# A change to a kernel

A Trainium2 kernel in raw Bass. Each change is traced through the code before it is run; then its result is given, and at the end why.

## The inputs

The reference program's inputs, by name, type and shape:

~~~text
x: float32 [12500, 96]
src: int32 [200000]
dst: int32 [200000]
edge_attr_32: float32 [200000, 32]
L1_gnn_W1_msg: float32 [96, 96]
L1_gnn_W1_edge: float32 [32, 96]
L1_gnn_W1_root: float32 [96, 96]
L1_gnn_b1: float32 [96]
L1_gnn_W2_msg: float32 [96, 96]
L1_gnn_W2_edge: float32 [32, 96]
L1_gnn_W2_root: float32 [96, 96]
L1_gnn_b2: float32 [96]
~~~

## The kernel

This version passes the check below. Parts that the changes do not touch are left out, as marked.

~~~python
from contextlib import ExitStack
import numpy as np
import concourse.bass as bass
from concourse import mybir
F32 = mybir.dt.float32
BF16 = mybir.dt.bfloat16
I32 = mybir.dt.int32
U32 = mybir.dt.uint32
ALU = mybir.AluOpType
ACT = mybir.ActivationFunctionType
AXIS = mybir.AxisListType
P = 128
N, D = 12500, 96
E, DE = 200000, 32
GRP = 4
GROUPS = -(-E // (P * GRP))
COLS = GROUPS * GRP
SLOTS = P * COLS
RING = 8
UNIT = 4
HOTS = 4
SCANS = 4
SWEEPS = -(-GROUPS // RING)
LAST = GROUPS - (SWEEPS - 1) * RING
W = GRP * P
TILES = -(-N // P)
LEFT = N - (TILES - 1) * P
CHUNK = 7
CHUNKS = TILES // CHUNK
NPAD = P * TILES
X = D + 2
WIDE = NPAD + P
BIG = float(np.finfo(np.float32).max)
EPS = 1e-5
SLOPE = 0.01
ROUNDS = 4
ARENA = 10112
BANK = 512
PREP_START = 3
PREP_ALL = 13
PREP_MAX = 17
assert CHUNK * CHUNKS == TILES and CHUNKS % 2 == 0 and RING == 2 * UNIT and UNIT < LAST < RING
assert 6 * COLS <= TILES * D and N < NPAD
def known(q):
    return isinstance(q, int)
def after(q, n):
    return q >= n if known(q) else True
def pipeline(engine, body, lag):
    first = 2 + lag + (2 + lag) % 2
    pairs = (CHUNKS - first - 1) // 2
# ... lines 51 to 57 left out
def has(k, lag):
    return 0 <= k - lag < CHUNKS if known(k) else True
def gnn(nc, x, srcs, cur, prev, nxt, cur_r, prev_r, eat, wm1, we1, wr1, b1, wm2, we2, wr2, b2, out):
    with ExitStack() as ctx:
        def sb(name, shape, dt=F32):
            return ctx.enter_context(nc.sbuf_tensor(name, shape, dt))
        def sem(name):
            return ctx.enter_context(nc.semaphore(name))
        def sems(name, of, slots=0):
            one = (lambda n: [sem(f"{n}_slot{s}") for s in range(slots)]) if slots else sem
            return {k: one(f"{name}_{k}") for k in of}
        flags = nc.dram_tensor("flags", (SLOTS,), F32).ap()
        tables = [nc.dram_tensor(f"table{r}", (NPAD, D), F32).ap() for r in range(ROUNDS)]
        comp = sb("comp", [X, WIDE])
# ... lines 72 to 74 left out
        cur_i, prev_i, next_i = (part[k].bitcast(I32) for k in range(3))
        hi_i, relf = prev_i, part[1]
        node1, startf, endf = part[3:6]
        row_cur, row_prev, row_flag = part[0].bitcast(I32), part[1].bitcast(I32), part[2]
        src_sb = sb("src_sb", [P, COLS], U32)
        meta = sb("meta", [P, 3, COLS], BF16)
        start_b = sb("start_b", [P, COLS], BF16)
        base = sb("base", [1, COLS], I32)
        node_base = sb("node_base", [1, TILES], I32)
        base_f = sb("base_f", [1, TILES])
        counts = sb("counts", [1, TILES])
        rows = sb("rows", [P, RING, GRP, X])
        arena = sb("arena", [P, ARENA])
        def carve(at, shape, dt=F32, parts=P):
            n = int(np.prod(shape[1:]))
            w = n if dt == F32 else n // 2
            v = arena[0:parts, at:at + w]
            v = v if dt == F32 else v.bitcast(dt)
            names = "abcd"[:len(shape) - 1]
            if len(names) > 1:
                v = v.rearrange(f"p ({' '.join(names)}) -> p {' '.join(names)}",
                                **{c: m for c, m in zip(names, shape[1:])})
            return v, at + w
        hot, at = carve(0, [P, HOTS, GRP, P])
        tile_hot, at2 = carve(at, [P, HOTS, GRP, TILES], BF16)
        fe, at = carve(at, [P, 2, UNIT * W])
        run, at = carve(at, [D, SCANS, W], parts=D)
        runT, at = carve(at, [P, SCANS, GRP, D])
        assert max(at, at2) <= ARENA
        win_c, at = carve(0, [P, 2, CHUNK, X])
        spread_c, at = carve(at, [P, 2, CHUNK, P])
        hbuf, at = carve(at, [P, 2, CHUNK, D])
        nout, at = carve(at, [P, 2, CHUNK, D])
        hT, at = carve(at, [D + 1, 2, CHUNK * P], parts=D + 1)
        tmp, at = carve(at, [P, CHUNK, D])
        win_f, at = carve(at, [X, 2, CHUNK, P], parts=X)
# ... lines 111 to 114 left out
        tile_at = sb("tile_at", [P, TILES])
        stats = sb("stats", [P, 2, CHUNK, 6])
        mv = sb("mv", [P, 2, CHUNK, 2])
        std = sb("std", [P, 2, CHUNK])
        rstd = sb("rstd", [P, 2, CHUNK])
        nbias = sb("nbias", [P, 2, CHUNK])
        eps = sb("eps", [P, 1])
        ident = sb("ident", [P, P])
        ident_b = sb("ident_b", [P, P], BF16)
        upto_b = sb("upto_b", [P, P], BF16)
        ones_b = sb("ones_b", [P, 1], BF16)
        iota_0 = sb("iota_0", [P, P])
        iota_1 = sb("iota_1", [P, P])
        iota_b = sb("iota_b", [P, P], BF16)
        wcat = sb("wcat", [D + 1, 2, 2 * D])
        we = sb("we", [P, 2, D])
        ps = ctx.enter_context(nc.psum_tensor("ps", [P, 8 * BANK], F32))
        WIN, ROWS, RUNT, COUNT = 0, 2 * BANK, 6 * BANK, 2 * BANK
        TRANS, PROD = 2 * BANK, 4 * BANK
        SPREAD = {0: (4 * BANK, 6 * BANK), 1: (0, 0), 2: (0, 0), 3: (4 * BANK, 6 * BANK)}
        LAG_SPREAD = {0: 1, 1: 0, 2: 0, 3: 1}
        LAG_PROD = {1: 2, 2: 2}
        LAGS = {0: 1, 1: 3, 2: 3, 3: 1}
        POOL_HOTS = {0: 2, 1: 7, 2: 5, 3: 4}
        rounds, sums, maxima, projected = range(ROUNDS), (0, 1), (2, 3), (1, 2)
# ... lines 140 to 142 left out
        const, xpad = sem("constants_made"), sem("x_padding_made")
        pool_go, dve_go = sem("pool_goes_on"), sem("dve_goes_on")
        prep, dveinit, cleared = sem("prep_steps"), sem("dve_init"), sem("comp_cleared")
        ranked = sem("ranks_in_psum")
        landed = {r: [sem(f"rows_landed_{r}_slot{k}") for k in range(RING)] for r in rounds}
        fe_in = sems("flags_and_edge_features_in", maxima, 2)
        ids_ready = sem("node_ids_in_rows")
        hot_ready, picked = sems("onehots_ready", rounds), sems("window_ready", rounds)
        folded = sems("window_in_comp", rounds)
        tile_ready, counted = sem("tile_onehots_ready"), sem("segments_counted")
        count_steps = sem("count_steps")
        rows_ps, scanned = sems("rows_in_psum", maxima), sems("scanned", maxima)
        runT_ps, runT_sb = sems("running_transposed", maxima), sems("running_in_sbuf", maxima)
        wins = sems("windows_copied", rounds)
        win_ps, win_sb = sems("windows_transposed", rounds), sems("windows_in_sbuf", rounds)
        spread_1h, spread_ps = sems("spread_onehots_of_pool", rounds), sems("nodes_in_psum", rounds)
        spread_1h_dve = sems("spread_onehots_of_dve", [r for r in rounds if POOL_HOTS[r] < CHUNK])
        rel_ready, stepA = sems("node_rel_ready", rounds), sems("node_steps", rounds)
# ... lines 161 to 163 left out
        prod, root_sb = sems("products_ready", projected), sems("root_ready", projected)
# ... lines 165 to 167 left out
        STEPS = {0: 4, 1: 2, 2: 2, 3: 3}
        READ = {0: 3, 1: 1, 2: 1, 3: 1}
        def table_view(t, q):
            return t[bass.ds(q * (CHUNK * P), CHUNK * P), :].rearrange("(t p) d -> p t d", p=P)
        def chunk(buffer, q):
            return buffer[:, bass.ds(q * (CHUNK * D), CHUNK * D)].rearrange("p (t d) -> p t d", t=CHUNK)
        def sweeps(engine, body):
            body(0, RING)
            with engine.Fori(1, SWEEPS - 1) as i:
                body(i, RING)
            body(SWEEPS - 1, LAST)
        def numbers(engine, ap):
            return nc.values_load_multi_w_load_instructions(
                ap, engines=[engine], min_val=0, max_val=NPAD,
                skip_runtime_bounds_check_because="ranks are below the count of nodes")[1]
        block = ctx.enter_context(nc.Block())
        @block.sync
        def _(sp):
            sp.wait_ge(xpad, 1)
            def load_x(g):
                t0, t1 = 2 * CHUNK * g, min(2 * CHUNK * (g + 1), TILES - 1)
                sp.dma_start(xs[:, t0 * D:t1 * D].rearrange("p (t d) -> p t d", d=D),
                             x[t0 * P:t1 * P, :].rearrange("(t p) d -> p t d", p=P)).then_inc(s_x[g], 16)
                if t1 == TILES - 1:
                    sp.dma_start(xs[0:LEFT, t1 * D:], x[t1 * P:N, :]).then_inc(s_x[g], 16)
# ... lines 193 to 206 left out
            def store_table(r):
                with sp.Fori(0, CHUNKS // 2) as i:
                    for s in range(2):
                        if r == 0:
                            sp.wait_ge(stepA[0], (i * 2 + s) * STEPS[0] + READ[0])
                        else:
                            sp.wait_ge(out_sb[r], i * 2 + (s + 1))
                        sp.dma_start(table_view(tables[r + 1], i * 2 + s), nout[:, s]).then_inc(tstored[r + 1][s], 16)
            def load_units(r):
                def unit(i, u, n):
                    if after(i, 1):
                        sp.wait_ge(scanned[r], i * RING + (u * UNIT - UNIT))
                    at = bass.ds(i * (RING * W) + u * UNIT * W, n * W)
                    sp.dma_start(fe[0:D, u, 0:n * W],
                                 flags[at].rearrange("(a n) -> a n", a=1).to_broadcast([D, n * W])).then_inc(fe_in[r][u], 16)
                    sp.dma_start(fe[D:P, u, 0:n * W], eat[:, at]).then_inc(fe_in[r][u], 16)
# ... lines 223 to 242 left out
            with sp.Fori(0, CHUNKS - 1) as q:
                sp.wait_ge(stepA[3], q * STEPS[3] + STEPS[3])
                sp.dma_start(table_view(out, q), chunk(xs, q)).then_inc(out_stored, 16)
            sp.wait_ge(stepA[3], CHUNKS * STEPS[3])
            t0 = TILES - CHUNK
            sp.dma_start(out[t0 * P:(TILES - 1) * P, :].rearrange("(t p) d -> p t d", p=P),
                         xs[:, t0 * D:(TILES - 1) * D].rearrange("p (t d) -> p t d", d=D)).then_inc(out_stored, 16)
            sp.dma_start(out[(TILES - 1) * P:N, :], xs[0:LEFT, (TILES - 1) * D:]).then_inc(out_stored, 16)
            sp.wait_ge(out_stored, 16 * (CHUNKS + 1))
        @block.gpsimd
        def _(pool):
            pool.memset(ident[:], 0.0).then_inc(const, 1)
            pool.memset(ident_b[:], 0.0).then_inc(const, 1)
            pool.memset(upto_b[:], 1.0).then_inc(const, 1)
            pool.memset(ones_b[:], 1.0).then_inc(const, 1)
            pool.wait_ge(const, 4)
            for eye in (ident, ident_b):
                pool.affine_select(out=eye[:], in_=eye[:], compare_op=ALU.not_equal, fill=1.0, base=0,
                                   pattern=[[-1, P]], channel_multiplier=1).then_inc(const, 1)
            pool.affine_select(out=upto_b[:], in_=upto_b[:], compare_op=ALU.is_ge, fill=0.0, base=0,
                               pattern=[[1, P]], channel_multiplier=-1).then_inc(const, 1)
            pool.wait_ge(const, 7)
            pool.affine_select(out=upto_b[:], in_=upto_b[:], compare_op=ALU.is_gt, fill=0.0, base=0,
                               pattern=[[0, P]], channel_multiplier=1).then_inc(const, 1)
            for to, w, step, first in ((iota_0, P, 1, 0), (iota_1, P, 1, 1), (iota_b, P, 1, 0), (tile_at, TILES, P, 0)):
                pool.iota(to[:], pattern=[[step, w]], base=first, channel_multiplier=0,
                          allow_small_or_imprecise_dtypes=True).then_inc(const, 1)
            pool.memset(comp[:], 0.0).then_inc(cleared, 1)
            pool.wait_ge(s_src, 16)
            for r in range(ROUNDS):
                for s in range(2):
                    pool.wait_ge(tstored[r][s], 16 * (CHUNKS // 2))
                used = picked[r] if r in sums else rows_ps[r]
                for g in range(GROUPS):
                    if g >= RING:
                        pool.wait_ge(used, g - RING + 1)
                    for j in range(GRP):
                        c = g * GRP + j
                        pool.indirect_dma_start(rows[:, g % RING, j, 0:D], None, tables[r][:, :],
                                                bass.IndirectOffsetOnAxis(src_sb[:, c:c + 1], 0)
                                                ).then_inc(landed[r][g % RING], 16)
                pool.wait_ge(folded[r], COLS)
                def spread(k, s):
                    if not has(k, 0):
                        return
                    pool.wait_ge(rel_ready[r], k + 1)
                    if after(k, 2):
                        pool.wait_ge(spread_ps[r], k - 1)
                    pool.sem_inc(pool_go, 1)
                    for j in range(POOL_HOTS[r]):
                        pool.tensor_scalar(spread_c[:, s, j, :], iota_1[:, :], rel_c[:, s, j:j + 1],
                                           None, ALU.is_equal).then_inc(spread_1h[r], 1)
                pipeline(pool, spread, 0)
        @block.scalar
        def _(act):
# ... lines 298 to 303 left out
            def deviation(k, q, s):
                act.wait_ge(aggr_done[k], q * CHUNK + CHUNK)
                if after(q, 2):
                    act.wait_ge(rstd_done[k], q - 1)
                act.activation(std[:, s], mv[:, s, :, 1], ACT.Sqrt, bias=eps[:, 0:1]).then_inc(std_done[k], 1)
            def norm(k, q, s):
                act.wait_ge(nbias_done[k], q + 1)
                if after(q, 2):
                    if k == 0:
                        act.wait_ge(tstored[0][s], (q // 2) * 16)
                    else:
                        act.wait_ge(ht_ps[1], q - 1)
                for j in range(CHUNK):
                    m = act.activation(hbuf[:, s, j, :], xs[:, bass.ds(q * (CHUNK * D) + j * D, D)], ACT.Relu,
                                       bias=nbias[:, s, j:j + 1], scale=rstd[:, s, j:j + 1])
                m.then_inc(normed[k], 1)
            for q in range(CHUNKS + 1):
                if q < CHUNKS:
                    deviation(0, q, q % 2)
                if q:
                    norm(0, q - 1, (q - 1) % 2)
            for r in range(ROUNDS):
                def stage_ids(i, n):
                    for j in range(n):
                        g = i * RING + j
                        if after(i, 1):
                            act.wait_ge(picked[0], g - (RING - 1))
                        act.copy(rows[:, j, :, D + 1], node1[:, bass.ds(i * (RING * GRP) + j * GRP, GRP)]
                                 ).then_inc(ids_ready, 1)
                def copy_running(g, slot):
                    act.wait_ge(runT_ps[r], g + 1)
                    if after(g, SCANS):
                        act.wait_ge(picked[r], g - (SCANS - 1))
                    act.copy(runT[:, slot % SCANS].rearrange("p k d -> p (k d)"),
                             ps[:, RUNT + slot % 2 * BANK:RUNT + slot % 2 * BANK + GRP * D]).then_inc(runT_sb[r], 1)
                def windows(g, slot):
                    act.wait_ge(picked[r], g + 1)
                    for j, at in enumerate(numbers(act.engine, base[0:1, bass.ds(g * GRP, GRP)])):
                        if not (known(g) and g == 0 and j == 0):
                            act.wait_ge(folded[r], g * GRP + j)
                        act.copy(comp[0:D, bass.ds(at, P)], ps[0:D, WIN + slot % 2 * BANK + j * P:WIN + slot % 2 * BANK + (j + 1) * P]
                                 ).then_inc(folded[r], 1)
                def extract(i, n):
                    for j in range(n):
                        g = i * RING + j
                        if after(g, 1):
                            copy_running(g - 1, j - 1)
                        if after(g, 2):
                            windows(g - 2, j - 2)
                if r == 0:
                    act.wait_ge(prep, PREP_ALL)
                    sweeps(act, stage_ids)
                elif r in maxima:
                    sweeps(act, extract)
                    copy_running(GROUPS - 1, LAST - 1)
                    windows(GROUPS - 2, LAST - 2)
                    windows(GROUPS - 1, LAST - 1)
                act.wait_ge(folded[r], COLS)
                if r == 0:
                    act.wait_ge(count_steps, 4)
                def windows_of(k, s):
                    w = X if r == 0 else D
                    starts = numbers(act.engine, node_base[0:1, bass.ds(k * CHUNK, CHUNK)])
                    if after(k, 2):
                        act.wait_ge(win_ps[r], k - 1)
                    for j, at in enumerate(starts):
                        act.copy(win_f[0:w, s, j, :], comp[0:w, bass.ds(at, P)]).then_inc(wins[r], 1)
                def stage_rel(k, s):
                    if after(k, 2):
                        act.wait_ge(spread_1h[r], (k - 1) * POOL_HOTS[r])
                        if r in spread_1h_dve:
                            act.wait_ge(spread_1h_dve[r], (k - 1) * (CHUNK - POOL_HOTS[r]))
                    act.copy(rel_c[:, s], node_rel[:, bass.ds(k * CHUNK, CHUNK)]).then_inc(rel_ready[r], 1)
                def nodes(k, s):
                    if known(k) and k == 0:
                        if r:
                            stage_rel(0, 0)
                        windows_of(0, 0)
                    if has(k, 0):
                        act.wait_ge(win_ps[r], k + 1)
                        if after(k, 2):
                            act.wait_ge(spread_ps[r], k - 1)
                        w = X if r == 0 else D
                        act.copy(win_c[:, s, :, 0:w], ps[:, 0:CHUNK * P].rearrange("p (t c) -> p t c", c=P)[:, :, 0:w]
                                 ).then_inc(win_sb[r], 1)
                    if r in projected and has(k, LAG_PROD[r] + 1):
                        q, qs = k - LAG_PROD[r] - 1, (s + LAG_PROD[r] + 1) % 2
                        act.wait_ge(prod[r], q + 1)
                        if after(q, 2):
                            act.wait_ge(tstored[r + 1][qs], (q - qs) * 8)
                        pv = ps[:, PROD:PROD + CHUNK * 256].rearrange("p (t c) -> p t c", c=256)
                        act.copy(nout[:, qs], pv[:, :, 0:D]).then_inc(out_sb[r], 1)
                        rv = pv[:, :, D:2 * D]
                        if known(q) and q == CHUNKS - 1:
                            act.wait_ge(prod[r], CHUNKS + 1)
                            rv = ps[:, SPREAD[r][qs]:SPREAD[r][qs] + CHUNK * P].rearrange("p (t c) -> p t c", c=P)[:, :, 0:D]
                        act.copy(chunk(root, q), rv).then_inc(root_sb[r], 1)
                    if r == 1 and has(k, 1):
                        deviation(1, k - 1, 1 - s)
                    if not known(k) or k + 1 < CHUNKS:
                        if r:
                            stage_rel(k + 1, 1 - s)
                        windows_of(k + 1, 1 - s)
                    if r == 1 and has(k, 1):
                        norm(1, k - 1, 1 - s)
                pipeline(act, nodes, LAGS[r])
        @block.tensor
        def _(pe):
            pe.wait_ge(const, 12)
            pe.wait_ge(prep, PREP_START)
            for a in range(0, COLS, BANK):
                b = min(a + BANK, COLS)
                pe.matmul(ps[:, a:b], upto_b[:, :], start_b[:, a:b], start=True, stop=True)
            for a in range(0, COLS, BANK):
                b = min(a + BANK, COLS)
                m = pe.matmul(ps[0:1, 4 * BANK + a:4 * BANK + b], ones_b[:, :], start_b[:, a:b], start=True, stop=True)
            m.then_inc(ranked, 1)
            for r in range(ROUNDS):
                def sum_windows(i, n):
                    w = X if r == 0 else D
                    for j in range(n):
                        g = i * RING + j
                        pe.wait_ge(hot_ready[r], g + 1)
                        if r == 0:
                            pe.wait_ge(ids_ready, g + 1)
                        pe.wait_ge(landed[r][j], i * (16 * GRP) + 16 * GRP)
                        if after(g, 2):
                            pe.wait_ge(folded[r], g * GRP - GRP)
                        at = WIN + j % 2 * BANK
                        for k in range(GRP):
                            m = pe.matmul(ps[0:w, at + k * P:at + (k + 1) * P], rows[:, j, k, 0:w], hot[:, j % HOTS, k, :],
                                          start=True, stop=True)
                        m.then_inc(picked[r], 1)
                        if r == 0:
                            pe.wait_ge(tile_ready, g + 1)
                            last = known(g) and g == GROUPS - 1
                            pe.matmul(ps[0:1, COUNT:COUNT + GRP * TILES], ones_b[:, :],
                                      tile_hot[:, j % HOTS].rearrange("p k t -> p (k t)"),
                                      start=(known(g) and g == 0), stop=last, skip_group_check=True).then_inc(counted, 1)
                def rows_of(i, g, slot):
                    u, q = slot // UNIT, slot % UNIT
                    if q == 0:
                        pe.wait_ge(fe_in[r][u], i * 32 + 32)
                    pe.wait_ge(landed[r][slot], i * (16 * GRP) + 16 * GRP)
                    if after(g, 2):
                        pe.wait_ge(scanned[r], g - 1)
                    at = ROWS + slot % 2 * BANK
                    pe.matmul(ps[0:D, at:at + W], we[D:P, r - 2, :], fe[D:P, u, q * W:(q + 1) * W], start=True, stop=False)
                    for k in range(GRP):
                        m = pe.matmul(ps[0:D, at + k * P:at + (k + 1) * P], rows[:, slot, k, 0:D], ident[:, :],
                                      start=False, stop=(k == GRP - 1))
                    m.then_inc(rows_ps[r], 1)
                def back(g, slot):
                    pe.wait_ge(scanned[r], g + 1)
                    if after(g, 2):
                        pe.wait_ge(runT_sb[r], g - 1)
                    for k in range(GRP):
                        at = RUNT + slot % 2 * BANK + k * D
                        m = pe.transpose(ps[:, at:at + D], run[:, slot % SCANS, k * P:(k + 1) * P], ident[0:D, 0:D])
                    m.then_inc(runT_ps[r], 1)
                def pick(g, slot):
                    pe.wait_ge(runT_sb[r], g + 1)
                    pe.wait_ge(hot_ready[r], g + 1)
                    if after(g, 2):
                        pe.wait_ge(folded[r], g * GRP - GRP)
                    for k in range(GRP):
                        at = WIN + slot % 2 * BANK + k * P
                        m = pe.matmul(ps[0:D, at:at + P], runT[:, slot % SCANS, k, :], hot[:, slot % HOTS, k, :],
                                      start=True, stop=True)
                    m.then_inc(picked[r], 1)
                def max_windows(i, n):
                    for j in range(n):
                        g = i * RING + j
                        rows_of(i, g, j)
                        if after(g, 1):
                            back(g - 1, j - 1)
                        if after(g, 2):
                            pick(g - 2, j - 2)
                if r in sums:
                    pe.wait_ge(prep, PREP_ALL)
                    sweeps(pe, sum_windows)
                else:
                    if r == 2:
                        pe.wait_ge(s_w, 16 * 8)
                    sweeps(pe, max_windows)
                    back(GROUPS - 1, LAST - 1)
                    pick(GROUPS - 2, LAST - 2)
                    pick(GROUPS - 1, LAST - 1)
                pe.wait_ge(folded[r], COLS)
                w = X if r == 0 else D
                lag = LAG_SPREAD[r]
                def nodes(k, s):
                    if has(k, 0):
                        pe.wait_ge(wins[r], k * CHUNK + CHUNK)
                        if after(k, 1):
                            pe.wait_ge(win_sb[r], k)
                            if lag == 0:
                                pe.wait_ge(stepA[r], (k - 1) * STEPS[r] + READ[r])
                        for j in range(CHUNK):
                            m = pe.transpose(ps[:, j * P:j * P + w], win_f[0:w, s, j, :], ident[0:w, 0:w])
                        m.then_inc(win_ps[r], 1)
                    if r in projected and has(k, LAG_PROD[r]):
                        q, qs = k - LAG_PROD[r], (s + LAG_PROD[r]) % 2
                        if r == 1:
                            pe.wait_ge(normed[1], q + 1)
                        else:
                            pe.wait_ge(stepA[2], q * STEPS[2] + STEPS[2])
                        if after(q, 1):
                            pe.wait_ge(ht_sb[r], q)
                        for j in range(CHUNK):
                            m = pe.transpose(ps[0:D, TRANS + j * P:TRANS + (j + 1) * P], hbuf[:, qs, j, :], ident[:, :])
                        m.then_inc(ht_ps[r], 1)
                    if has(k, lag):
                        q, qs = k - lag, (s + lag) % 2
                        pe.wait_ge(win_sb[r], q + 1)
                        pe.wait_ge(spread_1h[r], q * POOL_HOTS[r] + POOL_HOTS[r])
                        if r in spread_1h_dve:
                            pe.wait_ge(spread_1h_dve[r], q * (CHUNK - POOL_HOTS[r]) + (CHUNK - POOL_HOTS[r]))
                        if lag and after(q, 2):
                            pe.wait_ge(stepA[r], (q - 2) * STEPS[r] + READ[r])
                        at_spread = SPREAD[r][qs]
                        for j in range(CHUNK):
                            m = pe.matmul(ps[:, at_spread + j * P:at_spread + j * P + w], spread_c[:, qs, j, :],
                                          win_c[:, qs, j, 0:w], start=True, stop=True)
                        m.then_inc(spread_ps[r], 1)
                    if r in projected and has(k, LAG_PROD[r]):
                        q, qs = k - LAG_PROD[r], (s + LAG_PROD[r]) % 2
                        pe.wait_ge(ht_sb[r], q + 1)
                        if after(q, 1):
                            pe.wait_ge(root_sb[r], q)
                        elif r == 1:
                            pe.wait_ge(s_w, 16 * 8)
                        last = known(q) and q == CHUNKS - 1
                        cols = D if last else 2 * D
                        for j in range(CHUNK):
                            m = pe.matmul(ps[:, PROD + 256 * j:PROD + 256 * j + cols], hT[:, qs, j * P:(j + 1) * P],
                                          wcat[:, r - 1, 0:cols], start=True, stop=True)
                        m.then_inc(prod[r], 1)
                        if last:
                            pe.wait_ge(stepA[r], q * STEPS[r] + READ[r])
                            at_spread = SPREAD[r][qs]
                            for j in range(CHUNK):
                                m = pe.matmul(ps[:, at_spread + j * P:at_spread + j * P + D], hT[:, qs, j * P:(j + 1) * P],
                                              wcat[:, r - 1, D:2 * D], start=True, stop=True)
                            m.then_inc(prod[r], 1)
                pipeline(pe, nodes, LAGS[r])
        @block.vector
        def _(dve):
            steps = [0]
            def step(ins):
                steps[0] += 1
                ins.then_inc(prep, 1)
                dve.wait_ge(prep, steps[0])
# ... lines 557 to 579 left out
            for q in range(CHUNKS + 1):
                if q < CHUNKS:
                    if q % 2 == 0:
                        dve.wait_ge(s_x[q // 2], 32 if q == CHUNKS - 2 else 16)
                    stats_of(0, q, q % 2)
                if q:
# ... lines 586 to 597 left out
            tot = ps[0:1, 4 * BANK:4 * BANK + COLS]
            dve.wait_ge(const, 12)
            step(dve.tensor_tensor_scan(incl, iota_1[0:1, 0:1].to_broadcast([1, COLS]), tot, 0.0, ALU.mult, ALU.add))
            step(dve.tensor_tensor(incl, incl, tot, ALU.subtract))
            step(dve.scalar_tensor_tensor(base[:], incl, -1.0, startf[0:1], ALU.add, ALU.add))
            step(dve.scalar_tensor_tensor(node1, cur_i, 1.0, startf, ALU.add, ALU.mult))
            step(dve.memset(rows[:, :, :, D], 1.0))
            assert steps[0] == PREP_ALL
            for r in range(ROUNDS):
                def hots(g, slot):
                    if after(g, HOTS):
                        dve.wait_ge(picked[r], g - (HOTS - 1))
                    at = bass.ds(g * GRP, GRP)
                    rel = meta[:, 0 if r in sums else 2, at].unsqueeze(2).to_broadcast([P, GRP, P])
                    ids = iota_b[:, :].unsqueeze(1).to_broadcast([P, GRP, P])
                    dve.tensor_tensor(hot[:, slot % HOTS], ids, rel, ALU.is_equal).then_inc(hot_ready[r], 1)
                    if r == 0:
                        if after(g, HOTS):
                            dve.wait_ge(counted, g - (HOTS - 1))
                        tile = meta[:, 1, at].unsqueeze(2).to_broadcast([P, GRP, TILES])
                        ids = iota_b[:, 0:TILES].unsqueeze(1).to_broadcast([P, GRP, TILES])
                        dve.tensor_tensor(tile_hot[:, slot % HOTS], ids, tile, ALU.is_equal).then_inc(tile_ready, 1)
                def fold(g, slot):
                    w = X if r == 0 else D
                    dve.wait_ge(picked[r], g + 1)
                    for j, at in enumerate(numbers(dve.engine, base[0:1, bass.ds(g * GRP, GRP)])):
                        if not (known(g) and g * GRP + j == 0):
                            dve.wait_ge(folded[r], g * GRP + j)
                        win = comp[0:w, bass.ds(at, P)]
                        of = WIN + slot % 2 * BANK + j * P
                        dve.tensor_tensor(win, win, ps[0:w, of:of + P], ALU.add).then_inc(folded[r], 1)
                def scan(i, g, slot):
                    if slot % UNIT == 0:
                        dve.wait_ge(fe_in[r][slot // UNIT], i * 32 + 32)
                    dve.wait_ge(rows_ps[r], g + 1)
                    if after(g, SCANS):
                        dve.wait_ge(runT_ps[r], g - (SCANS - 1))
                    if known(g) and g == 0:
                        initial = 0.0
                    else:
                        dve.wait_ge(scanned[r], g)
                        initial = run[:, (slot - 1) % SCANS, W - 1:W]
                    q = slot % UNIT
                    dve.tensor_tensor_scan(run[:, slot % SCANS], fe[0:D, slot // UNIT, q * W:(q + 1) * W],
                                           ps[0:D, ROWS + slot % 2 * BANK:ROWS + slot % 2 * BANK + W], initial,
                                           ALU.min, ALU.max).then_inc(scanned[r], 1)
                def add_windows(i, n):
                    for j in range(n):
                        g = i * RING + j
                        if not (known(g) and g + 2 >= GROUPS):
                            hots(g + 2, j + 2)
                        fold(g, j)
                def run_maxima(i, n):
                    for j in range(n):
                        g = i * RING + j
                        scan(i, g, j)
                        hots(g, j)
                for s in range(2):
                    dve.wait_ge(tstored[r][s], 16 * (CHUNKS // 2))
                if r in sums:
                    hots(0, 0)
                    hots(1, 1)
                if r == 0:
                    dve.wait_ge(s_next, 16)
                    step(dve.tensor_tensor(endf, cur_i, next_i, ALU.not_equal))
                    step(dve.tensor_tensor(relf, relf, endf, ALU.mult))
                    step(dve.scalar_tensor_tensor(relf, endf, -1.0, relf, ALU.add, ALU.add))
                    step(dve.tensor_copy(meta[:, 2, :], relf))
                    assert steps[0] == PREP_MAX
                    dve.wait_ge(cleared, 1)
                if r == 1:
                    dve.wait_ge(wins[0], TILES)
                    dve.memset(comp[0:D, :], 0.0).then_inc(cleared, 1)
                    dve.wait_ge(cleared, 2)
                    dve.wait_ge(s_row, 32)
                    dve.tensor_tensor(row_flag, row_cur, row_prev, ALU.not_equal).then_inc(flag_row, 1)
                    dve.wait_ge(flag_row, 1)
                    dve.tensor_scalar(row_flag, row_flag, -2.0, 1.0, ALU.mult, ALU.add).then_inc(flag_row, 1)
                    dve.wait_ge(flag_row, 2)
                    dve.tensor_scalar(row_flag, row_flag, BIG, None, ALU.mult).then_inc(flag_row, 1)
                sweeps(dve, add_windows if r in sums else run_maxima)
                if r == 0:
                    dve.wait_ge(counted, GROUPS)
                    count = ps[0:1, COUNT:COUNT + GRP * TILES].rearrange("p (k t) -> p t k", k=GRP)
                    dve.tensor_reduce(counts[:], count, AXIS.X, ALU.add).then_inc(count_steps, 1)
                    dve.wait_ge(count_steps, 1)
                    dve.tensor_tensor_scan(base_f[:], iota_1[0:1, 0:1].to_broadcast([1, TILES]), counts[:], 0.0,
                                           ALU.mult, ALU.add).then_inc(count_steps, 1)
                    dve.wait_ge(count_steps, 2)
                    dve.tensor_tensor(base_f[:], base_f[:], counts[:], ALU.subtract).then_inc(count_steps, 1)
                    dve.wait_ge(count_steps, 3)
                    dve.tensor_copy(node_base[:], base_f[:]).then_inc(count_steps, 1)
                dve.wait_ge(folded[r], COLS)
                lag = LAG_SPREAD[r]
                if r in projected:
                    dve.memset(hT[D:D + 1], 1.0).then_inc(dve_go, 1)
                def spread_of(k, s):
                    dve.wait_ge(rel_ready[r], k + 1)
                    if after(k, 2):
                        dve.wait_ge(spread_ps[r], k - 1)
                    for j in range(POOL_HOTS[r], CHUNK):
                        dve.tensor_scalar(spread_c[:, s, j, :], iota_1[:, :], rel_c[:, s, j:j + 1],
                                          None, ALU.is_equal).then_inc(spread_1h_dve[r], 1)
                def nodes(k, s):
                    if r == 0 and has(k, 0):
                        dve.wait_ge(win_sb[0], k + 1)
                        if after(k, 2):
                            dve.wait_ge(spread_1h[0], (k - 1) * POOL_HOTS[0])
                            dve.wait_ge(spread_1h_dve[0], (k - 1) * (CHUNK - POOL_HOTS[0]))
                        at = bass.ds(k * CHUNK, CHUNK)
                        dve.tensor_tensor(rel_c[:, s], win_c[:, s, :, D + 1], tile_at[:, at],
                                          ALU.subtract).then_inc(rel_ready[0], 1)
                        dve.tensor_tensor(node_rel[:, at], win_c[:, s, :, D + 1], tile_at[:, at],
                                          ALU.subtract).then_inc(dve_go, 1)
                    if r in projected and has(k, LAG_PROD[r]):
                        q, qs = k - LAG_PROD[r], (s + LAG_PROD[r]) % 2
# ... lines 714 to 731 left out
                    def a(ins, done):
                        ins.then_inc(stepA[r], 1)
                        if done < n:
                            dve.wait_ge(stepA[r], q * n + done)
# ... lines 736 to 765 left out
_INS = ["x", "srcs", "cur", "prev", "nxt", "cur_r", "prev_r", "eat", "W1_msg", "W1_edge", "W1_root", "b1",
        "W2_msg", "W2_edge", "W2_root", "b2"]
def kernel(x, src, dst, edge_attr_32, L1_gnn_W1_msg, L1_gnn_W1_edge, L1_gnn_W1_root, L1_gnn_b1,
# ... lines 769 to 771 left out
    def by_batch(v):
        return np.ascontiguousarray(v.reshape(COLS, P).T)
# ... lines 774 to 783 left out
    for name, value in zip(_INS, values):
        a = np.ascontiguousarray(value)
        arrays[f"in_{name}"] = a
        args.append(nc.dram_tensor(f"in_{name}", a.shape, mybir.dt.from_np(a.dtype), kind="ExternalInput").ap())
    args.append(nc.dram_tensor("out_0", (N, D), F32, kind="ExternalOutput").ap())
# ... lines 789 to 792 left out
~~~

## The check

Each version is built for the chip and then run in the instruction-level simulator with its race detector on. The run must end, and the outputs must be finite and agree with the reference within bounds. A version can fail by a data race, a semaphore race, a deadlock, NaN or inf, wrong values, a read of memory that it has not written, or a refusal by the build. The simulator fills memory that was never written with NaN and refuses most reads of bytes that still belong to an earlier tile.

## Change 1, to the kernel above

~~~diff
--- before.py
+++ after.py
@@ -18,7 +18,9 @@
 SLOTS = P * COLS
 RING = 8
 UNIT = 4
-HOTS = 4
+HOTS = {0: 8, 1: 8, 2: 4, 3: 4}
+AHEAD = 6
+BANKS = 4
 SCANS = 4
 SWEEPS = -(-GROUPS // RING)
 LAST = GROUPS - (SWEEPS - 1) * RING
@@ -29,7 +31,7 @@
 CHUNKS = TILES // CHUNK
 NPAD = P * TILES
 X = D + 2
-WIDE = NPAD + P
+WIDE = NPAD + W
 BIG = float(np.finfo(np.float32).max)
 EPS = 1e-5
 SLOPE = 0.01
@@ -37,8 +39,8 @@
 ARENA = 10112
 BANK = 512
 PREP_START = 3
-PREP_ALL = 13
-PREP_MAX = 17
+PREP_ALL = 14
+PREP_MAX = 18
 assert CHUNK * CHUNKS == TILES and CHUNKS % 2 == 0 and RING == 2 * UNIT and UNIT < LAST < RING
 assert 6 * COLS <= TILES * D and N < NPAD
 def known(q):
@@ -78,7 +80,6 @@
         row_cur, row_prev, row_flag = part[0].bitcast(I32), part[1].bitcast(I32), part[2]
         src_sb = sb("src_sb", [P, COLS], U32)
         meta = sb("meta", [P, 3, COLS], BF16)
-        start_b = sb("start_b", [P, COLS], BF16)
         base = sb("base", [1, COLS], I32)
         node_base = sb("node_base", [1, TILES], I32)
         base_f = sb("base_f", [1, TILES])
@@ -95,9 +96,10 @@
                 v = v.rearrange(f"p ({' '.join(names)}) -> p {' '.join(names)}",
                                 **{c: m for c, m in zip(names, shape[1:])})
             return v, at + w
-        hot, at = carve(0, [P, HOTS, GRP, P])
-        tile_hot, at2 = carve(at, [P, HOTS, GRP, TILES], BF16)
-        fe, at = carve(at, [P, 2, UNIT * W])
+        start_b, _ = carve(0, [P, COLS], BF16)
+        hot, at2 = carve(0, [P, HOTS[0], GRP, P])
+        tile_hot, at2 = carve(at2, [P, HOTS[0], GRP, TILES], BF16)
+        fe, at = carve(HOTS[2] * GRP * P, [P, 2, UNIT * W])
         run, at = carve(at, [D, SCANS, W], parts=D)
         runT, at = carve(at, [P, SCANS, GRP, D])
         assert max(at, at2) <= ARENA
@@ -119,17 +121,18 @@
         rstd = sb("rstd", [P, 2, CHUNK])
         nbias = sb("nbias", [P, 2, CHUNK])
         eps = sb("eps", [P, 1])
+        zero = sb("zero", [P, 1])
         ident = sb("ident", [P, P])
         ident_b = sb("ident_b", [P, P], BF16)
         upto_b = sb("upto_b", [P, P], BF16)
         ones_b = sb("ones_b", [P, 1], BF16)
-        iota_0 = sb("iota_0", [P, P])
         iota_1 = sb("iota_1", [P, P])
         iota_b = sb("iota_b", [P, P], BF16)
         wcat = sb("wcat", [D + 1, 2, 2 * D])
         we = sb("we", [P, 2, D])
         ps = ctx.enter_context(nc.psum_tensor("ps", [P, 8 * BANK], F32))
-        WIN, ROWS, RUNT, COUNT = 0, 2 * BANK, 6 * BANK, 2 * BANK
+        WIN = (0, BANK, 4 * BANK, 5 * BANK)
+        ROWS, RUNT, COUNT = 2 * BANK, 6 * BANK, 2 * BANK
         TRANS, PROD = 2 * BANK, 4 * BANK
         SPREAD = {0: (4 * BANK, 6 * BANK), 1: (0, 0), 2: (0, 0), 3: (4 * BANK, 6 * BANK)}
         LAG_SPREAD = {0: 1, 1: 0, 2: 0, 3: 1}
@@ -148,7 +151,7 @@
         fe_in = sems("flags_and_edge_features_in", maxima, 2)
         ids_ready = sem("node_ids_in_rows")
         hot_ready, picked = sems("onehots_ready", rounds), sems("window_ready", rounds)
-        folded = sems("window_in_comp", rounds)
+        folded, zeroed = sems("window_in_comp", rounds), sems("window_zeroed", rounds)
         tile_ready, counted = sem("tile_onehots_ready"), sem("segments_counted")
         count_steps = sem("count_steps")
         rows_ps, scanned = sems("rows_in_psum", maxima), sems("scanned", maxima)
@@ -176,9 +179,9 @@
             with engine.Fori(1, SWEEPS - 1) as i:
                 body(i, RING)
             body(SWEEPS - 1, LAST)
-        def numbers(engine, ap):
+        def numbers(engine, ap, top=NPAD):
             return nc.values_load_multi_w_load_instructions(
-                ap, engines=[engine], min_val=0, max_val=NPAD,
+                ap, engines=[engine], min_val=0, max_val=top,
                 skip_runtime_bounds_check_because="ranks are below the count of nodes")[1]
         block = ctx.enter_context(nc.Block())
         @block.sync
@@ -264,9 +267,10 @@
             pool.wait_ge(const, 7)
             pool.affine_select(out=upto_b[:], in_=upto_b[:], compare_op=ALU.is_gt, fill=0.0, base=0,
                                pattern=[[0, P]], channel_multiplier=1).then_inc(const, 1)
-            for to, w, step, first in ((iota_0, P, 1, 0), (iota_1, P, 1, 1), (iota_b, P, 1, 0), (tile_at, TILES, P, 0)):
+            for to, w, step, first in ((iota_1, P, 1, 1), (iota_b, P, 1, 0), (tile_at, TILES, P, 0)):
                 pool.iota(to[:], pattern=[[step, w]], base=first, channel_multiplier=0,
                           allow_small_or_imprecise_dtypes=True).then_inc(const, 1)
+            pool.memset(zero[:], 0.0).then_inc(const, 1)
             pool.memset(comp[:], 0.0).then_inc(cleared, 1)
             pool.wait_ge(s_src, 16)
             for r in range(ROUNDS):
@@ -281,7 +285,7 @@
                         pool.indirect_dma_start(rows[:, g % RING, j, 0:D], None, tables[r][:, :],
                                                 bass.IndirectOffsetOnAxis(src_sb[:, c:c + 1], 0)
                                                 ).then_inc(landed[r][g % RING], 16)
-                pool.wait_ge(folded[r], COLS)
+                pool.wait_ge(folded[r], GROUPS)
                 def spread(k, s):
                     if not has(k, 0):
                         return
@@ -323,6 +327,11 @@
                 if q:
                     norm(0, q - 1, (q - 1) % 2)
             for r in range(ROUNDS):
+                def clear(g, slot):
+                    if after(g, BANKS):
+                        act.wait_ge(folded[r], g - (BANKS - 1))
+                    w, at = X if r == 0 else D, WIN[slot % BANKS]
+                    act.copy(ps[0:w, at:at + W], zero[0:w, 0:1].to_broadcast([w, W])).then_inc(zeroed[r], 1)
                 def stage_ids(i, n):
                     for j in range(n):
                         g = i * RING + j
@@ -330,6 +339,10 @@
                             act.wait_ge(picked[0], g - (RING - 1))
                         act.copy(rows[:, j, :, D + 1], node1[:, bass.ds(i * (RING * GRP) + j * GRP, GRP)]
                                  ).then_inc(ids_ready, 1)
+                        clear(g, j)
+                def clear_windows(i, n):
+                    for j in range(n):
+                        clear(i * RING + j, j)
                 def copy_running(g, slot):
                     act.wait_ge(runT_ps[r], g + 1)
                     if after(g, SCANS):
@@ -338,11 +351,11 @@
                              ps[:, RUNT + slot % 2 * BANK:RUNT + slot % 2 * BANK + GRP * D]).then_inc(runT_sb[r], 1)
                 def windows(g, slot):
                     act.wait_ge(picked[r], g + 1)
-                    for j, at in enumerate(numbers(act.engine, base[0:1, bass.ds(g * GRP, GRP)])):
-                        if not (known(g) and g == 0 and j == 0):
-                            act.wait_ge(folded[r], g * GRP + j)
-                        act.copy(comp[0:D, bass.ds(at, P)], ps[0:D, WIN + slot % 2 * BANK + j * P:WIN + slot % 2 * BANK + (j + 1) * P]
-                                 ).then_inc(folded[r], 1)
+                    at, = numbers(act.engine, base[0:1, bass.ds(g * GRP, 1)])
+                    if not (known(g) and g == 0):
+                        act.wait_ge(folded[r], g)
+                    of = WIN[slot % BANKS]
+                    act.copy(comp[0:D, bass.ds(at, W)], ps[0:D, of:of + W]).then_inc(folded[r], 1)
                 def extract(i, n):
                     for j in range(n):
                         g = i * RING + j
@@ -350,15 +363,22 @@
                             copy_running(g - 1, j - 1)
                         if after(g, 2):
                             windows(g - 2, j - 2)
+                        if not (known(g) and g + 2 >= GROUPS):
+                            clear(g + 2, j + 2)
                 if r == 0:
                     act.wait_ge(prep, PREP_ALL)
+                    act.wait_ge(const, 12)
                     sweeps(act, stage_ids)
-                elif r in maxima:
+                elif r == 1:
+                    sweeps(act, clear_windows)
+                else:
+                    clear(0, 0)
+                    clear(1, 1)
                     sweeps(act, extract)
                     copy_running(GROUPS - 1, LAST - 1)
                     windows(GROUPS - 2, LAST - 2)
                     windows(GROUPS - 1, LAST - 1)
-                act.wait_ge(folded[r], COLS)
+                act.wait_ge(folded[r], GROUPS)
                 if r == 0:
                     act.wait_ge(count_steps, 4)
                 def windows_of(k, s):
@@ -418,6 +438,10 @@
                 b = min(a + BANK, COLS)
                 m = pe.matmul(ps[0:1, 4 * BANK + a:4 * BANK + b], ones_b[:, :], start_b[:, a:b], start=True, stop=True)
             m.then_inc(ranked, 1)
+            def window_places(g, slot):
+                at = WIN[slot % BANKS]
+                offs = numbers(pe.engine, base[0:1, bass.ds(g * GRP + 1, GRP - 1)], W - P)
+                return [slice(at, at + P)] + [bass.ds(off + at, P) for off in offs]
             for r in range(ROUNDS):
                 def sum_windows(i, n):
                     w = X if r == 0 else D
@@ -427,18 +451,17 @@
                         if r == 0:
                             pe.wait_ge(ids_ready, g + 1)
                         pe.wait_ge(landed[r][j], i * (16 * GRP) + 16 * GRP)
-                        if after(g, 2):
-                            pe.wait_ge(folded[r], g * GRP - GRP)
-                        at = WIN + j % 2 * BANK
-                        for k in range(GRP):
-                            m = pe.matmul(ps[0:w, at + k * P:at + (k + 1) * P], rows[:, j, k, 0:w], hot[:, j % HOTS, k, :],
-                                          start=True, stop=True)
+                        places = window_places(g, j)
+                        pe.wait_ge(zeroed[r], g + 1)
+                        for k, at in enumerate(places):
+                            m = pe.matmul(ps[0:w, at], rows[:, j, k, 0:w], hot[:, j % HOTS[r], k, :],
+                                          start=(k == 0), stop=(k == GRP - 1), skip_group_check=True)
                         m.then_inc(picked[r], 1)
                         if r == 0:
                             pe.wait_ge(tile_ready, g + 1)
                             last = known(g) and g == GROUPS - 1
                             pe.matmul(ps[0:1, COUNT:COUNT + GRP * TILES], ones_b[:, :],
-                                      tile_hot[:, j % HOTS].rearrange("p k t -> p (k t)"),
+                                      tile_hot[:, j % HOTS[r]].rearrange("p k t -> p (k t)"),
                                       start=(known(g) and g == 0), stop=last, skip_group_check=True).then_inc(counted, 1)
                 def rows_of(i, g, slot):
                     u, q = slot // UNIT, slot % UNIT
@@ -464,12 +487,11 @@
                 def pick(g, slot):
                     pe.wait_ge(runT_sb[r], g + 1)
                     pe.wait_ge(hot_ready[r], g + 1)
-                    if after(g, 2):
-                        pe.wait_ge(folded[r], g * GRP - GRP)
-                    for k in range(GRP):
-                        at = WIN + slot % 2 * BANK + k * P
-                        m = pe.matmul(ps[0:D, at:at + P], runT[:, slot % SCANS, k, :], hot[:, slot % HOTS, k, :],
-                                      start=True, stop=True)
+                    places = window_places(g, slot)
+                    pe.wait_ge(zeroed[r], g + 1)
+                    for k, at in enumerate(places):
+                        m = pe.matmul(ps[0:D, at], runT[:, slot % SCANS, k, :], hot[:, slot % HOTS[r], k, :],
+                                      start=(k == 0), stop=(k == GRP - 1), skip_group_check=True)
                     m.then_inc(picked[r], 1)
                 def max_windows(i, n):
                     for j in range(n):
@@ -489,7 +511,7 @@
                     back(GROUPS - 1, LAST - 1)
                     pick(GROUPS - 2, LAST - 2)
                     pick(GROUPS - 1, LAST - 1)
-                pe.wait_ge(folded[r], COLS)
+                pe.wait_ge(folded[r], GROUPS)
                 w = X if r == 0 else D
                 lag = LAG_SPREAD[r]
                 def nodes(k, s):
@@ -602,30 +624,32 @@
             step(dve.scalar_tensor_tensor(base[:], incl, -1.0, startf[0:1], ALU.add, ALU.add))
             step(dve.scalar_tensor_tensor(node1, cur_i, 1.0, startf, ALU.add, ALU.mult))
             step(dve.memset(rows[:, :, :, D], 1.0))
+            by_group = base[:].rearrange("a (g k) -> a g k", k=GRP)
+            step(dve.tensor_tensor(by_group[:, :, 1:GRP], by_group[:, :, 1:GRP],
+                                   by_group[:, :, 0:1].to_broadcast([1, GROUPS, GRP - 1]), ALU.subtract))
             assert steps[0] == PREP_ALL
             for r in range(ROUNDS):
                 def hots(g, slot):
-                    if after(g, HOTS):
-                        dve.wait_ge(picked[r], g - (HOTS - 1))
+                    if after(g, HOTS[r]):
+                        dve.wait_ge(picked[r], g - (HOTS[r] - 1))
                     at = bass.ds(g * GRP, GRP)
                     rel = meta[:, 0 if r in sums else 2, at].unsqueeze(2).to_broadcast([P, GRP, P])
                     ids = iota_b[:, :].unsqueeze(1).to_broadcast([P, GRP, P])
-                    dve.tensor_tensor(hot[:, slot % HOTS], ids, rel, ALU.is_equal).then_inc(hot_ready[r], 1)
+                    dve.tensor_tensor(hot[:, slot % HOTS[r]], ids, rel, ALU.is_equal).then_inc(hot_ready[r], 1)
                     if r == 0:
-                        if after(g, HOTS):
-                            dve.wait_ge(counted, g - (HOTS - 1))
+                        if after(g, HOTS[r]):
+                            dve.wait_ge(counted, g - (HOTS[r] - 1))
                         tile = meta[:, 1, at].unsqueeze(2).to_broadcast([P, GRP, TILES])
                         ids = iota_b[:, 0:TILES].unsqueeze(1).to_broadcast([P, GRP, TILES])
-                        dve.tensor_tensor(tile_hot[:, slot % HOTS], ids, tile, ALU.is_equal).then_inc(tile_ready, 1)
+                        dve.tensor_tensor(tile_hot[:, slot % HOTS[r]], ids, tile, ALU.is_equal).then_inc(tile_ready, 1)
                 def fold(g, slot):
                     w = X if r == 0 else D
                     dve.wait_ge(picked[r], g + 1)
-                    for j, at in enumerate(numbers(dve.engine, base[0:1, bass.ds(g * GRP, GRP)])):
-                        if not (known(g) and g * GRP + j == 0):
-                            dve.wait_ge(folded[r], g * GRP + j)
-                        win = comp[0:w, bass.ds(at, P)]
-                        of = WIN + slot % 2 * BANK + j * P
-                        dve.tensor_tensor(win, win, ps[0:w, of:of + P], ALU.add).then_inc(folded[r], 1)
+                    at, = numbers(dve.engine, base[0:1, bass.ds(g * GRP, 1)])
+                    if not (known(g) and g == 0):
+                        dve.wait_ge(folded[r], g)
+                    win, of = comp[0:w, bass.ds(at, W)], WIN[slot % BANKS]
+                    dve.tensor_tensor(win, win, ps[0:w, of:of + W], ALU.add).then_inc(folded[r], 1)
                 def scan(i, g, slot):
                     if slot % UNIT == 0:
                         dve.wait_ge(fe_in[r][slot // UNIT], i * 32 + 32)
@@ -644,8 +668,8 @@
                 def add_windows(i, n):
                     for j in range(n):
                         g = i * RING + j
-                        if not (known(g) and g + 2 >= GROUPS):
-                            hots(g + 2, j + 2)
+                        if not (known(g) and g + AHEAD >= GROUPS):
+                            hots(g + AHEAD, j + AHEAD)
                         fold(g, j)
                 def run_maxima(i, n):
                     for j in range(n):
@@ -655,8 +679,8 @@
                 for s in range(2):
                     dve.wait_ge(tstored[r][s], 16 * (CHUNKS // 2))
                 if r in sums:
-                    hots(0, 0)
-                    hots(1, 1)
+                    for g in range(AHEAD):
+                        hots(g, g)
                 if r == 0:
                     dve.wait_ge(s_next, 16)
                     step(dve.tensor_tensor(endf, cur_i, next_i, ALU.not_equal))
@@ -687,7 +711,7 @@
                     dve.tensor_tensor(base_f[:], base_f[:], counts[:], ALU.subtract).then_inc(count_steps, 1)
                     dve.wait_ge(count_steps, 3)
                     dve.tensor_copy(node_base[:], base_f[:]).then_inc(count_steps, 1)
-                dve.wait_ge(folded[r], COLS)
+                dve.wait_ge(folded[r], GROUPS)
                 lag = LAG_SPREAD[r]
                 if r in projected:
                     dve.memset(hT[D:D + 1], 1.0).then_inc(dve_go, 1)
~~~

### Trace

1. Hunks in order.
 - Constants: `HOTS` becomes per round (8, 8, 4, 4); `AHEAD = 6` and `BANKS = 4` are new; `WIDE = NPAD + W`; `PREP_ALL` is 14, `PREP_MAX` 18.
 - SBUF: `start_b` moves into the arena at 0; `hot` and `tile_hot` get 8 slots; `fe` starts at `HOTS[2] * GRP * P`; `zero` is added, `iota_0` removed.
 - PSUM: `WIN = (0, BANK, 4 * BANK, 5 * BANK)`, four banks instead of two.
 - Semaphores: `zeroed` per round; `folded` counts groups, not columns.
 - `numbers` takes `top`. Pool: one iota fewer, a memset of `zero`, a wait on GROUPS.
 - Scalar: `clear` zeroes a window bank; `windows` copies 512 columns at once.
 - Tensor: `window_places` reads offsets and accumulates four matmuls into one bank.
 - Vector: `base` entries 1 to 3 of each group become offsets; `fold` adds 512 columns; hots run 6 ahead.

2. Sizes. GROUPS = 391, COLS = 1564, SWEEPS = 49, LAST = 7, TILES = 98, CHUNKS = 14. Arena words: `hot` 0 to 4096, `tile_hot` to 4096 + 8*4*98/2 = 5664. In maxima, `fe` 2048 to 6144, `run` to 8192, `runT` to 9728. All are under 10112. `comp` grows 1536 B per partition; `start_b` (3128 B) and `iota_0` (512 B) leave, so SBUF shrinks.

3. Does `start_b`, words 0 to 782, collide with `hot` slots 0 and 1? Its readers are the matmuls that end with `m.then_inc(ranked, 1)`. The vector wait on `ranked` is left out. `hots` of round 0 follow the step that reads `tot` from those matmuls' output, and PE matmuls complete in program order, as the Trainium skill's TensorE page states. The order then rests on the unprinted wait that guards `tot`; nothing printed contradicts it. In prep, `hbuf` starts at 1372 + 1792 = 3164, clear of `start_b`.

4. Counts. `const`: 4 + 2 + 1 + 1 + 3 iotas + 1 memset = 12, matching `wait_ge(const, 12)`; scalar now waits for it before reading `zero`. `prep`: 13 + the new step = 14, then four more = 18. Both agree.

5. Offsets. The new step subtracts entry 0 from entries 1 to 3 and does not write entry 0. `step` waits for it. Scalar and PE wait `PREP_ALL` before any load of `base`. A column holds 128 slots, so offset k is at most 128k, at most 384 = `W - P`; 384 + 128 = 512 stays inside a bank. `comp` has room: `NPAD + W`.

6. Accumulation. k = 0 has start: it clears the bank's bits and overwrites 128 columns. Later matmuls overwrite where clear and add where set; columns that no matmul names keep the zeros of `clear`. That matches the PSUM rule of the Trainium skill. All four use the same w, so the same quadrants. In sum rounds the four column windows add; in maxima each segment ends once, so the sum has one nonzero term, and a later group's copy starts at a rank that has not ended. Values are right.

7. Cycle in round 0? `hots(g + 6)` waits `picked >= g - 1`; `clear(g)` waits `folded >= g - 3`; pick g needs `zeroed >= g + 1` and `ids_ready >= g + 1`. For g = 0, clears 0 to 3 need no fold, pick 0 goes, fold 0 goes, clear 4 goes. For g = 100, clear 100 needs fold 96, which needs pick 96, and `zeroed` 97 has been given. At g = 390 the loop has no hots. No cycle.
 In maxima `extract(g)` runs `windows(g-2)` before `clear(g+2)`; `clear(g+2)` needs `folded >= g - 1`, already given by windows g-2. No cycle.

8. Slots reused between steady trips: `clear(g)` follows fold g-4, which followed pick g-4, so bank 0 at g = 4 is free. The steady state closes at `act.wait_ge(folded[r], g - (BANKS - 1))`.

9. The first trips of each round skip that wait: `if after(g, BANKS)`. Who last used banks 0, 1, 4 and 5?
 Round 0: bank 4 held `tot`, read by vector steps before `PREP_ALL`; scalar waits that. Closed.

10. Round 1. Scalar leaves `pipeline(act, nodes, LAGS[0])` and meets `elif r == 1: sweeps(act, clear_windows)`, with no wait between. clear(0) and clear(1) write banks 0 and 1; these held the window transposes, read by scalar's own `win_c` copy after `win_ps[0] >= 14`. Closed.
 clear(2) writes `WIN[2] = 4 * BANK`, clear(3) `5 * BANK`. In round 0, `SPREAD[0] = (4 * BANK, 6 * BANK)`, so even chunks have their spread at 4*BANK to 4*BANK + 866, banks 4 and 5. Chunk 12 is the last even chunk.

11. Is spread 12 finished before clear(2)? PE runs with lag 1: at k = 13 it transposes chunk 13 and increments `win_ps`, and only then does the matmuls of q = 12 and `spread_ps`. Scalar at k = 13 waits `win_ps[0] >= 14` and `spread_ps[0] >= k - 1 = 12`, which covers chunks 0 to 11. At k = 14 `has(14, 0)` is false, round 0 is not in `projected`, and no `stage_rel` follows. So scalar has waited for neither `spread_ps` 13 nor any `stepA[0]`. Vector's READ of chunk 12 is signalled only on `stepA[0]`, which scalar does not wait on. The body of `pipeline` is partly left out, but the printed `nodes` and the helpers it calls hold every scalar wait of round 0 from chunk 0 on.

12. Does another wait in round 1 order them? `clear(2)` has g < 4, so no `folded[1]` wait, and `clear` reads only `zero`. None. PE's spread matmuls and vector's reads of chunk 12 in banks 4 and 5 are therefore unordered with ACT writes to the same columns of partitions 0 to 95. The engines are independent; the Trainium skill's PSUM page makes two engines in one bank and quadrant a collision.

13. Rounds 2 and 3. After round 1 and 2, scalar's last read waits `prod >= CHUNKS + 1`, and PE waited `stepA` before that final matmul in bank 0. Banks 4 and 5 held PROD, read by scalar itself. These starts are ordered.

14. Weighing: round 0 is sound; the first unclosed access is clear(2) and clear(3) at the start of round 1, against chunk 12's spread, on every schedule because no wait orders them. Wrong values could follow but come later than the race. The forecast is a data race in PSUM banks 4 and 5.

Verdict before the run: it fails with a data race (chance of passing: 6 in 100).

### Result

The version failed with a data race.

~~~text
RaceCondition: Single-core race (core 0)
WRITE(ps) without proper synchronization with prior op READ(ps) which is Activation instruction #1014, but this WRITE is only synchronized with Activation instructions through #1013.
Prior Instruction I-21666 : ACT TensorCopy wait:S[nodes_in_psum_0]>=12 out=[dt.float32@arena_set+686:[[10112, 128], [1, 686]]] in=[dt.float32@ps_set:[[4096, 128], [128, 7], [1, 98]]]  update:S[windows_in_sbuf_0]++1
Current Instruction I-21667 : ACT TensorCopy out=[dt.float32@ps_set:[[4096, 96], [1, 512]]] in=[dt.float32@zero_set:[[1, 96], [0, 512]]]  update:S[window_zeroed_1]++1
  F
~~~

## Trying a fix

Step 10 of the trace wrongly calls this pair closed. The prior instruction, I-21666, is scalar's last round-0 copy from `ps` into `win_c`; it increments `windows_in_sbuf_0`. The current one, I-21667, is `clear(0)` of round 1, writing 512 columns at bank 0. Activation #1014 reads, but scalar is synchronized only through #1013: queue order is not completion. The change set it off with `sweeps(act, clear_windows)`. A repair must wait for `win_sb[0]` at `CHUNKS`. The opening clears of rounds 2 and 3 repeat the slip after the root copy from bank 0 and the copies from `PROD`, so they need `root_sb[r - 1]` at `CHUNKS`. Steps 11 and 12's hazard, vector's chunk 12 in banks 4 and 5, needs `stepA[0]` at 12 * 4 + 3 = 51.

~~~diff
--- before.py
+++ after.py
@@ -371,6 +371,9 @@
                     sweeps(act, stage_ids)
                 elif r == 1:
+                    act.wait_ge(win_sb[0], CHUNKS)
+                    act.wait_ge(stepA[0], (CHUNKS - 2) * STEPS[0] + READ[0])
                     sweeps(act, clear_windows)
                 else:
+                    act.wait_ge(root_sb[r - 1], CHUNKS)
                     clear(0, 0)
                     clear(1, 1)
~~~

Each round's first clears now follow completion of the last readers of banks 0, 1, 4 and 5. `win_sb[0]` and `root_sb` each reach 14, and `stepA[0]` passes 51 on its way to 56. Scalar owes round 0 nothing more by then, so no cycle appears. No space is added. The remaining risk is a second fault hidden by the early stop, in the enlarged arena overlap or the sums' values; recounting the printed lines finds none. Chance of passing: 83 in 100.

The patched version passed the check.

The run confirms the added waits together and none of them alone; the patched version was not run on a chip. The patch cures the reported fault by making ACT wait at the start of round 1; its waits at the starts of rounds 2 and 3 are for other pairs. "A repair must wait for `win_sb[0]`" is too strong: `stepA[0]` past chunk 13's spread reads likely suffices, since PE waits `win_sb[0]` before that spread. That `READ[0]` follows vector's reads rests on left-out lines.

## Why change 1 failed

The rule of the check comes from the message: issue order on ACT does not order the read of one compute instruction before the write of a later one. In the earlier kernel PE made the first window writes to banks 0 and 1, after its own `pe.wait_ge(win_sb[r], q + 1)`; the ACT write is new.

Whether a chip would spoil this ACT read-then-write pair was not run: ACT's queue is strict FIFO, and the stale data measured between two instructions of one engine comes from a read after a write, while this pair is a write after a read. Vector's unordered access to banks 4 and 5 would be a collision on a chip if it overlapped `clear(2)` or `clear(3)` in the same bank and quadrant (PSUM page); that was not run either.

The trace in hindsight. The forecast of a data race was right, but by another pair than the reported one. Steps 11 and 12 decided it with `clear(2)` and `clear(3)` against chunk 12's spread. That pair is unordered in the printed lines, and the patched version orders it through `stepA[0]`; no run reported it. Step 10 is false in "Closed." for banks 0 and 1: ACT had not waited for its own `win_c` copy to complete. Step 13's "These starts are ordered" has the same gap: ACT had not waited for its own last reads to complete; the patched version adds `root_sb` for them, and no run tested that wait alone. Step 14's "the first unclosed access is clear(2) and clear(3)" should name `clear(0)`. Step 3 rested on a left-out wait, step 11 partly on `pipeline`.

To carry over. When an engine gains a write to a buffer that it or another engine has read, look for a wait on that read's own increment, or on one ordered after it, above all in first trips where a guard such as `after(g, BANKS)` skips the wait.
